# A change to a kernel

A Trainium2 kernel in raw Bass. Each change is traced through the code before it is run; then its result is given, and at the end why.

## The inputs

From the reference program:

~~~python
kernel_name = 'mk_conv_seq_d4_conv_nhwc256_r2_e030a0'
~~~

The reference program's inputs, by name, type and shape:

~~~text
x: float32 [4, 64, 128, 128]
L0_conv_w1: float32 [16, 64]
L0_conv_bn1_gamma: float32 [16]
L0_conv_bn1_beta: float32 [16]
L0_conv_bn1_mean: float32 [16]
L0_conv_bn1_var: float32 [16]
L0_conv_x_min: float32 [16, 4]
L0_conv_x_max: float32 [16, 4]
L0_conv_y_min: float32 [16, 4]
L0_conv_y_max: float32 [16, 4]
L0_conv_bn2_gamma: float32 [64]
L0_conv_bn2_beta: float32 [64]
L0_conv_bn2_mean: float32 [64]
L0_conv_bn2_var: float32 [64]
L1_conv_ln1_w: float32 [4, 64]
L1_conv_ln1_b: float32 [4, 64]
L1_conv_ln2_w: float32 [4, 64]
L1_conv_ln2_b: float32 [4, 64]
L1_conv_w1: float32 [4, 2, 64, 64]
L1_conv_w2: float32 [4, 2, 64, 64]
L1_conv_b1: float32 [4, 2, 64]
L1_conv_b2: float32 [4, 2, 64]
L1_conv_mlp_w1: float32 [4, 64, 256]
L1_conv_mlp_b1: float32 [4, 256]
L1_conv_mlp_w2: float32 [4, 256, 64]
L1_conv_mlp_b2: float32 [4, 64]
L2_conv_w1: float32 [16, 64]
L2_conv_bn1_gamma: float32 [16]
L2_conv_bn1_beta: float32 [16]
L2_conv_bn1_mean: float32 [16]
L2_conv_bn1_var: float32 [16]
L2_conv_x_min: float32 [16, 4]
L2_conv_x_max: float32 [16, 4]
L2_conv_y_min: float32 [16, 4]
L2_conv_y_max: float32 [16, 4]
L2_conv_bn2_gamma: float32 [64]
L2_conv_bn2_beta: float32 [64]
L2_conv_bn2_mean: float32 [64]
L2_conv_bn2_var: float32 [64]
L3_conv_w1: float32 [16, 64]
L3_conv_bn1_gamma: float32 [16]
L3_conv_bn1_beta: float32 [16]
L3_conv_bn1_mean: float32 [16]
L3_conv_bn1_var: float32 [16]
L3_conv_x_min: float32 [16, 4]
L3_conv_x_max: float32 [16, 4]
L3_conv_y_min: float32 [16, 4]
L3_conv_y_max: float32 [16, 4]
L3_conv_bn2_gamma: float32 [64]
L3_conv_bn2_beta: float32 [64]
L3_conv_bn2_mean: float32 [64]
L3_conv_bn2_var: float32 [64]
~~~

## The kernel

This version passes the check below. Parts that the changes do not touch are left out, as marked.

~~~python
from contextlib import ExitStack
import numpy as np
import concourse.bass as bass
from concourse import mybir
F32 = mybir.dt.float32
F16 = mybir.dt.float16
I32 = mybir.dt.int32
ALU = mybir.AluOpType
ACT = mybir.ActivationFunctionType
AX = mybir.AxisListType
P = 128
B, C = 4, 64
# ... lines 13 to 15 left out
L = 4
HID = 256
HC = HID // P
# ... lines 19 to 57 left out
def chain(eng, sem, count, ins):
    count[0] += 1
    ins.then_inc(sem, 1)
    eng.wait_ge(sem, count[0])
# ... lines 62 to 69 left out
def box_layer(nc, layer, const, w, turns, src, dst, zd, s_par, s_z_out):
    tag = f"box{layer}"
    par_before, z_before = layer * 16 * N_PAR, layer * 16 * UNITS // 4
    with ExitStack() as ctx:
# ... lines 74 to 77 left out
        def sem(name):
            return ctx.enter_context(nc.semaphore(f"{tag}_{name}"))
# ... lines 80 to 103 left out
        s_par1, s_var1, s_sqrt1, s_w1, s_bias1 = (sem(x) for x in ("par1", "var1", "sqrt1", "w1", "bias1"))
        s_par_c = sem("par_c")
        s_step, s_sqrt, s_var = (sem(x) for x in ("step", "sqrt", "var"))
        s_unit = [sem(f"unit{i}") for i in range(RING)]
        s_z_mm, s_z_dve, s_z_act = sem("z_mm"), sem("z_dve"), sem("z_act")
        s_z_first = [sem(f"z_first{b}") for b in range(B)]
        s_z_ld, s_x_ld = [sem(f"z_ld{i}") for i in range(3)], [sem(f"x_ld{i}") for i in range(3)]
        s_raw, s_clip, s_taps, s_bn2 = sem("raw"), sem("clip"), sem("taps"), sem("bn2")
        s_f1, s_h1, s_f2, s_pre, s_sum, s_relu = (sem(n) for n in ("f1", "h1", "f2", "pre", "sum", "relu"))
        s_out = [sem(f"out{i}") for i in range(4)]
        def bc(a):
            return a.partition_broadcast(P)
# ... lines 116 to 133 left out
        with nc.Block() as block:
            @block.sync
            def _(sp):
# ... lines 137 to 147 left out
                with nc.allow_non_contiguous_dma("small parameters"):
                    for i, n in enumerate(("bn1_gamma", "bn1_var")):
                        sp.dma_start(bn1r[:, i, :], bc(w[n])).then_inc(s_par1, 16)
                    for h in range(2):
                        sp.dma_start(w1t[h * C:(h + 1) * C, :], w["w1"].rearrange("k c -> c k")).then_inc(s_par1, 16)
# ... lines 153 to 178 left out
            def _(pool):
                par = [(bn2[:, i, :], bc(w[n])) for i, n in enumerate(("bn2_gamma", "bn2_beta", "bn2_mean", "bn2_var"))]
                for ax, names in enumerate((("p_max", "p_min"), ("q_max", "q_min"))):
                    for m, n in enumerate(names):
                        par.append((edges[:, ax, m, :], bc(w[n].rearrange("k n -> (k n)"))))
                par += [(delta[:, 0, :], const[DELTA_Z]), (delta[:, 1, :], const[DELTA]), (ident[:], const[IDENT])]
                assert len(par) == N_PAR
# ... lines 186 to 294 left out
            def _(act):
                with nc.allow_non_contiguous_dma("small parameters"):
                    for i, n in enumerate(("bn1_var", "bn1_gamma", "bn1_mean", "bn1_beta")):
                        act.dma_start(bn1c[:, i:i + 1], w[n].rearrange("(k a) -> k a", a=1).partition_broadcast(P // K)
# ... lines 299 to 400 left out
def box_rows(nc, layer, const, w, src, dst, zd, s_par, s_z_out):
# ... lines 402 to 404 left out
    with ExitStack() as ctx:
# ... lines 406 to 409 left out
        def sem(name):
            return ctx.enter_context(nc.semaphore(f"{tag}_{name}"))
# ... lines 412 to 433 left out
        s_par1, s_var1, s_sqrt1, s_w1, s_bias1 = (sem(n) for n in ("par1", "var1", "sqrt1", "w1", "bias1"))
        s_par_c = sem("par_c")
        s_step, s_sqrt, s_var = (sem(n) for n in ("step", "sqrt", "var"))
        s_image = [sem(f"image{t}") for t in range(UNITS)]
        s_turn, s_rows_dve, s_rows_act = sem("turn"), sem("rows_dve"), sem("rows_act")
        s_z_mm, s_z_dve, s_z_act = sem("z_mm"), sem("z_dve"), sem("z_act")
        s_z_ld = [sem(f"z_ld{i}") for i in range(3)]
        s_raw, s_clip, s_taps, s_bn2 = sem("raw"), sem("clip"), sem("taps"), sem("bn2")
        s_f1, s_h1, s_f2, s_pre, s_sum, s_relu = (sem(n) for n in ("f1", "h1", "f2", "pre", "sum", "relu"))
        s_out = [sem(f"out{i}") for i in range(4)]
        def bc(a):
            return a.partition_broadcast(P)
        with nc.Block() as block:
            @block.sync
            def _(sp):
                with nc.allow_non_contiguous_dma("small parameters"):
                    for i, n in enumerate(("bn1_gamma", "bn1_var")):
                        sp.dma_start(bn1r[:, i, :], bc(w[n])).then_inc(s_par1, 16)
                    for h in range(2):
                        sp.dma_start(w1t[h * C:(h + 1) * C, :], w["w1"].rearrange("k c -> c k")).then_inc(s_par1, 16)
# ... lines 454 to 473 left out
            def _(pool):
                par = [(bn2[:, i, :], bc(w[n])) for i, n in enumerate(("bn2_gamma", "bn2_beta", "bn2_mean", "bn2_var"))]
                for ax, names in enumerate((("p_max", "p_min"), ("q_max", "q_min"))):
                    for m, n in enumerate(names):
                        par.append((edges[:, ax, m, :], bc(w[n].rearrange("k n -> (k n)"))))
                par += [(delta[:, 0, :], const[DELTA_Z1]), (delta[:, 1, :], const[DELTA]), (ident[:], const[IDENT])]
                assert len(par) == N_PAR
# ... lines 481 to 583 left out
            def _(act):
                with nc.allow_non_contiguous_dma("small parameters"):
                    for i, n in enumerate(("bn1_var", "bn1_gamma", "bn1_mean", "bn1_beta")):
                        act.dma_start(bn1c[:, i:i + 1], w[n].rearrange("(k a) -> k a", a=1).partition_broadcast(P // K)
# ... lines 588 to 652 left out
                        pe.wait_ge(s_rows_act, 2 * u + 2)
                        pe.wait_ge(s_rows_dve, 2 * u + 2)
                        if u >= 2:
                            pe.wait_ge((s_z_dve, s_z_act)[u % 2], u // 2)
                        for j in range(4):
                            mm = nc.tensor.matmul(banks[z_banks[u % 2]][j * 2 * K:(j + 1) * 2 * K, :], w1bd[:],
                                                  rows[:, u % 2, j], start=True, stop=True)
                        mm.then_inc(s_z_mm, 1)
                def first(s):
                    k, b = divmod(s, B)
                    if b == 0:
                        pe.wait_ge(s_z_ld[k % 3], 16 * (k // 3 + 1))
                        pe.wait_ge(s_taps, k + 1)
                    if s >= 2:
                        pe.wait_ge(s_h1, s - 1)
                    nc.tensor.matmul(banks[s % 2][:], z[:, k % 3, b, :], taps[:, k % 3, 0].rearrange("p n i -> p (n i)"),
                                     start=True, stop=True).then_inc(s_f1, 1)
                def second(s):
                    k = s // B
                    if s == 1:
                        pe.wait_ge(s_z_dve, UNITS // 2)
                        pe.wait_ge(s_z_act, UNITS // 2)
                    if s >= 3:
                        pe.wait_ge(s_pre, s - 2)
                    pe.wait_ge(s_h1, s + 1)
                    for j in range(NB):
                        mm = nc.tensor.matmul(banks[2 + s % 3][:, j * P:(j + 1) * P], taps[:, k % 3, 1, j, :],
                                              half1[:, s % 2, j, :], start=True, stop=True)
                    mm.then_inc(s_f2, 1)
                first(0)
                for s in range(STEPS):
                    if s + 1 < STEPS:
                        first(s + 1)
                    second(s)
        clear(nc, [s_par1, s_par_c, s_var1, s_sqrt1, s_w1, s_bias1, s_step, s_sqrt, s_var, s_turn, s_rows_dve, s_rows_act,
                   s_z_mm, s_z_dve, s_z_act] + s_image + s_z_ld
                  + [s_raw, s_clip, s_taps, s_bn2, s_f1, s_h1, s_f2, s_pre, s_sum, s_relu] + s_out)
        nc.all_engine_barrier()
GROUPS_K = (K + 2) // 3
GROUP_STEPS = 3 * B
N_PAR = 4 + 4 + 3
N_CHUNK = 17
GROUPS = C // 4
HB = 8
BLOCKS = P // HB
SH = 2 * HB
LOADS = 4
# ... lines 700 to 706 stand in the diff
def image_of(n):
    return n // 8 * 2 + n % 2
def layer_of(n):
    return n // 2 % L
def fresh(n):
    return n < 0 or layer_of(n) == L - 1
def fresh_count(n):
    return sum(fresh(m) for m in range(-2, n) if m + 2 < RUNS)
U_INVERSE, U_FORWARD, U_SPECTRUM, U_BACKWARD, U_NEXT, U_END = 0, 4, 20, 39, 55, 59
REST_SLOTS = (3, 7, 17, 18)
FORWARD_SLOT, SPECTRUM_SLOT, BACKWARD_SLOT = 19, 23, 44
NEXT_SLOTS = (48, 49, 51, 53)
def parts_before(slot):
    if slot <= FORWARD_SLOT:
        return sum(slot > s for s in REST_SLOTS)
    if slot <= SPECTRUM_SLOT:
        return U_FORWARD + 4 * (slot - FORWARD_SLOT)
    if slot <= BACKWARD_SLOT:
        return min(U_SPECTRUM + slot - SPECTRUM_SLOT, U_BACKWARD)
    if slot <= NEXT_SLOTS[0]:
        return U_BACKWARD + 4 * (slot - BACKWARD_SLOT)
    return U_NEXT + sum(slot > s for s in NEXT_SLOTS)
def parts_in(q, s):
    return range(parts_before(4 * q + s), parts_before(4 * q + s + 1))
def chunk(i):
    return 1 if i == 0 else 4
def first_kw(i):
    return HALF if i == 0 else 4 * (i - 1)
def strip_row(k, u):
    return 112 - SH * k if u else SH * k
def block_row(q):
    return strip_row(q // 4, q // 2 % 2) + q % 2 * HB
def strip_pieces(k, u):
    if not u:
        return [(0, SH * k, SH)]
    return [(0, 113 - SH * k, SH)] if k else [(0, 113, SH - 1), (SH - 1, HALF, 1)]
def has_second(number):
    return 0 <= number < SETS * RUNS
def has_first(number):
    return 0 <= number < SETS * RUNS
FIRST_ROOT, END_ROOT = -7, SETS * RUNS - 1
def strips_of(r):
    if (r + 1) % SETS:
        order = ((1, 0, 3), (2, 0, 2), (1, 1, 1), (2, 1, 0))
    else:
        order = ((2, 0, 2), (1, 0, 1), (1, 1, 1), (2, 1, 0))
    return [(kind, u, lag) for kind, u, lag in order if (has_second(r + 1) if kind == 1 else has_first(r + 7))]
def strips_at(n, q):
    r = SETS * n + (q + 2) // 4
    lag = (1 - q) % 4
    return [(r, kind, u) for kind, u, at in strips_of(r) if at == lag] if FIRST_ROOT <= r < END_ROOT else []
def in_mag(r, kind, u):
    return (r + 1) % SETS == 0 and (kind, u) == (1, 1)
def squares_before(r, kind=None, u=None):
    n = sum(len(strips_of(m)) for m in range(FIRST_ROOT, r))
    return n if kind is None else n + [(k, v) for k, v, _ in strips_of(r)].index((kind, u))
# ... lines 763 to 785 left out
    elif j == 10:
        ins = V.scalar_tensor_tensor(out=total, in0=total, scalar=-0.5 * CUBIC ** 3, in1=v, op0=ALU.mult, op1=ALU.mult)
    else:
        ins = V.scalar_tensor_tensor(out=r, in0=total, scalar=1.5 * CUBIC, in1=r, op0=ALU.add, op1=ALU.mult)
    n[0] += 1
    return ins.then_inc(step, 1)
def afno_layers(nc, const, w, src, dst):
    with ExitStack() as ctx:
        def sb(name, shape, dtype=F32):
            return ctx.enter_context(nc.sbuf_tensor(f"a_{name}", shape, dtype))
        def sem(name):
            s = ctx.enter_context(nc.semaphore(f"a_{name}"))
            sems.append(s)
            return s
        def psum(name, cols=BANK):
            return ctx.enter_context(nc.psum_tensor(f"a_{name}", [P, cols], F32))
        sems = []
        wide = psum("wide", 2 * BANK)
        turned, result = psum("turned"), psum("result")
        bank = [psum(f"bank{i}") for i in range(4)]
        x = sb("x", [P, P, C])
        y = [sb(f"y{i}", [P, C, P]) for i in range(2)]
        g = sb("g", [P, KW, 2, C])
        iy = g[:].rearrange("p k r c -> p (k r c)")[:, 0:C * P].rearrange("p (h c) -> p h c", c=C)
        hidden = sb("hidden", [P, 2, HC, 2 * BANK])
        delta = sb("delta", [P, BANK])
        y2, yc = sb("y2", [P, 2, BANK]), sb("yc", [P, 2, BANK])
        sq = sb("sq", [P, SH, C])
        odd = sb("odd", [P, HB, C])
        upper = sb("upper", [P, C, SH])
        stage = sb("stage", [P, 2, SH, C])
        xf = sb("xf", [P, BANK])
        o1 = sb("o1", [P, BANK])
        o2 = sb("o2", [P, 3, 4, 2, C])
        mag = sb("mag", [P, 2, 4, 2, C])
        ends = sb("ends", [P, 2, 2, C])
        stat = sb("stat", [P, 4, SETS, 2, 2 * SH])
        ident, dft_w, dft_h, dft_hi, idft_e, idft_o, sym_e, sym_o = (
            sb(n, [P, P]) for n in ("ident", "dft_w", "dft_h", "dft_hi", "idft_e", "idft_o", "sym_e", "sym_o"))
        mix1_fold, mix2 = sb("mix1_fold", [P, L, P]), sb("mix2", [P, L, P])
        mix1_b, mix1_b0 = sb("mix1_b", [P, L]), sb("mix1_b0", [P, L])
        mix2_b = sb("mix2_b", [P, L, 2 * C])
        up_fold, up_b, up_b2 = sb("up_fold", [P, L, HID]), sb("up_b", [P, L, HC]), sb("up_b2", [P, L, HC])
        down, down_b = sb("down", [P, L, HC, C]), sb("down_b", [P, L])
        ln1, ln2 = sb("ln1", [P, L, 2]), sb("ln2", [P, L, 2])
        room = hidden[:].rearrange("p r j q -> p (r j q)")
        mix1, mix1_s = (room[:, i * L * P:(i + 1) * L * P].rearrange("p (l q) -> p l q", l=L) for i in range(2))
# ... lines 833 to 839 stand in the diff
        s_stage = sem("stage")
        s_step, s_act_step = sem("step"), sem("act_step")
        s_sq, s_sq_read, s_root, s_y, s_fold = (sem(n) for n in ("sq", "sq_read", "root", "y", "fold"))
        s_zero, s_fw, s_g_dve, s_g_act = (sem(n) for n in ("zero", "fw", "g_dve", "g_act"))
        s_fh, s_xf, s_mix1, s_o1, s_mix2, s_o2 = (sem(n) for n in ("fh", "xf", "mix1", "o1", "mix2", "o2"))
        s_mag, s_top, s_masked, s_sym, s_ends = (sem(n) for n in ("mag", "top", "masked", "sym", "ends"))
        s_ih, s_iy = sem("ih"), [sem("iy_dve"), sem("iy_act")]
        s_iw, s_odd, s_even, s_x, s_x_up = (sem(n) for n in ("iw", "odd", "even", "x", "x_up"))
        s_y2, s_tr, s_yc, s_up, s_hid, s_down, s_delta, s_back, s_res = (
            sem(n) for n in ("y2", "tr", "yc", "up", "hid", "down", "delta", "back", "res"))
        def four(a):
            return a.rearrange("p (a b) -> p a b", a=4)
        def rows(a):
            return a.rearrange("p (h c) -> p h c", c=C)
        def squares_of(r, kind, u):
            return mag[:].rearrange("p t k r c -> p (t k r) c") if in_mag(r, kind, u) else sq[:]
        def spilled(k, u, n):
            return 16 * (n + 1) * len(strip_pieces(k, u))
        def staged(k, u, n):
            i = fresh_count(n)
            return 16 * (SETS * i + k + 1 + (i + 1 if u else 0))
        def strip_of(n, k, u):
            row = strip_row(k, u)
            return stage[:, u] if fresh(n) else x[:, row:row + SH]
        def copy_spectrum(i, copy, negate, eng, step, count):
            ps, cs = four(bank[i % 4]), slice(4 * i, 4 * i + 4)
            re, im = ps[:, :, 0:KW].rearrange("p c k -> p k c"), ps[:, :, KW:P].rearrange("p c k -> p k c")
            copy(g[HALF:P, 1:KW - 1, 0, cs], im[HALF:P])
            chain(eng, step, count, negate(g[HALF:P, :, 1, cs], re[HALF:P]))
            copy(g[0:HALF + 1, :, 0, cs], re[0:HALF + 1])
            return copy(g[0:HALF + 1, 1:KW - 1, 1, cs], im[0:HALF + 1])
        def periods():
            for n in range(-2, RUNS + 1):
                for q in range(BLOCKS if n < RUNS else 2):
                    yield n, q
        def parts(n, q, s, inverse, forward, spectrum, backward):
            for u in parts_in(q, s):
                if u < U_FORWARD:
                    if 0 <= n < RUNS:
                        inverse(n, INVERSES // 2 + u)
                elif 0 <= n + 1 < RUNS:
                    if u < U_SPECTRUM:
                        forward(n + 1, u - U_FORWARD)
                    elif u < U_BACKWARD:
                        spectrum(n + 1, u - U_SPECTRUM)
                    elif u < U_NEXT:
                        backward(n + 1, u - U_BACKWARD)
                    else:
                        inverse(n + 1, u - U_NEXT)
        with nc.Block() as block:
# ... lines 890 to 976 left out
                    G.tensor_tensor(to, strip_of(n, k, u).rearrange("p h c -> p c h"), std.broadcast_to([P, C, SH]),
                                    ALU.mult).then_inc(s_y, 1)
                def fold(n, k, half):
                    number, m = SETS * (n + 2) + k, SH if k else SH - 1
                    yn, here = y[n % 2], slice(113 - SH * k, 113 - SH * k + m)
                    mirrored = slice(P - here.start, P - here.stop, -1)
                    if half == 0:
                        pool.wait_ge(s_y, 2 * number + 2)
                        if k == 0:
                            G.tensor_copy(yn[:, :, HALF:HALF + 1], upper[:, :, SH - 1:SH])
                        G.tensor_tensor(yn[:, :, here], yn[:, :, mirrored], upper[:, :, 0:m], ALU.subtract)
                    else:
                        G.tensor_tensor(yn[:, :, mirrored], yn[:, :, mirrored], upper[:, :, 0:m], ALU.add
                                        ).then_inc(s_fold, 1)
                def spectrum(n, t):
                    for j in ((t - 3,) if t < N_CHUNK + 1 else (t - 3, t - 2)):
                        if 0 <= j < N_CHUNK:
                            masked(n, j)
                def masked(n, j):
                    before, mask = N_CHUNK * n, mag[:, j % 2, :, 0]
                    kw, lo = first_kw(j), 1 if j < 2 else 0
                    pool.wait_ge(s_top, 2 * (before + j + 1))
                    if j < 2:
                        ins = G.tensor_tensor(ends[:, 1 - j], o2[:, j % 3, 0], mask[:, 0:1].broadcast_to([P, 2, C]), ALU.mult)
                    if j > 0:
                        for r in range(2):
                            to = slice(r * HALF + kw + lo, r * HALF + kw + 4)
                            ins = G.tensor_tensor(y[n % 2][:, :, to].rearrange("p c k -> p k c"), o2[:, j % 3, lo:4, r],
                                                  mask[:, lo:4], ALU.mult)
                    ins.then_inc(s_masked, 1)
                for n, q in periods():
                    Q = BLOCKS * n + q
                    m, k = (n, q // 4 - 1) if q >= 4 else (n - 1, SETS - 1)
                    comes = -2 <= m and m + 2 < RUNS
                    for s in range(4):
                        parts(n, q, s, inverse, other, spectrum, other)
                        if s == 0 and 0 <= Q + 2 < BLOCKS * RUNS:
                            normalise(Q + 2)
                        late = 1 if q == 10 else 0
                        if s - late in (0, 2) and comes:
                            if q % 4 == 2:
                                next_y(m, k, s // 2)
                            if q % 4 == 3:
                                fold(m, k, s // 2)
            @block.vector
            def _(dve):
# ... lines 1023 to 1029 stand in the diff
                    V.tensor_scalar(mix1_s[:, l], mix1[:, l], ln1[:, l, 0:1], None, ALU.mult)
                    V.tensor_scalar(up_s[:, l], up[:, l], ln2[:, l, 0:1], None, ALU.mult).then_inc(s_wscaled, 1)
                for l in range(L):
                    dve.wait_ge(s_wfold, l + 1)
                    V.tensor_copy(mix1_fold[:, l], bank[l][:, 0:P])
                    V.tensor_copy(up_fold[:, l], bank[l][:, P:P + HID])
                    V.scalar_tensor_tensor(out=mix1_b0[:, l:l + 1], in0=bank[l][:, P + HID:P + HID + 1], scalar=float(P),
                                           in1=mix1_b[:, l:l + 1], op0=ALU.mult, op1=ALU.add)
                    V.tensor_tensor(up_b2[:, l], bank[l][:, P + HID + 1:P + HID + 1 + HC], up_b[:, l], ALU.add
                                    ).then_inc(s_wready, 1)
                def inverse(n, j):
                    ev, od = rows(bank[2 * (j % 2)]), rows(bank[2 * (j % 2) + 1])
                    here, lo, m = slice(HB * j, HB * j + HB), 120 - HB * j, HB if j else HB - 1
                    if j % 2 == 0:
                        for u in range(2):
                            dve.wait_ge(s_reload[j + u], spilled(j // 2, u, n))
                    dve.wait_ge(s_iw, INVERSES * n + j + 1)
                    V.tensor_tensor(x[:, here], ev, x[:, here], ALU.add)
                    V.tensor_tensor(x[:, lo:lo + m], ev[:, ::-1][:, 0:m], x[:, lo:lo + m], ALU.add).then_inc(s_even, 1)
                    dve.wait_ge(s_even, INVERSES * n + j + 1)
                    dve.wait_ge(s_odd, INVERSES * n + j + 1)
                    row = slice(HB * j + HB - m, HB * j + HB)
                    V.tensor_tensor(x[:, row], od[:, 0:m][:, ::-1], x[:, row], ALU.add).then_inc(s_x, 1)
                def forward(n, i):
                    if i % 2 == 0:
                        if i == 0:
                            if n:
                                dve.wait_ge(s_iw, INVERSES * n)
                            V.memset(g[0:HALF, 0:KW:KW - 1, 1, :], 0.0)
                            V.memset(g[HALF:P, 0:KW:KW - 1, 0, :], 0.0).then_inc(s_zero, 1)
                            dve.wait_ge(s_zero, 2 * n + 1)
                        dve.wait_ge(s_fw, GROUPS * n + i + 1)
                        copy_spectrum(i, V.tensor_copy, lambda o, a: V.tensor_scalar(o, a, -1.0, None, ALU.mult),
                                      dve, s_step, count).then_inc(s_g_dve, 1)
                def spectrum(n, t):
                    m1, before = y[n % 2], N_CHUNK * n
                    if t == 0:
                        dve.wait_ge(s_g_dve, GROUPS // 2 * (n + 1))
                        dve.wait_ge(s_g_act, GROUPS // 2 * (n + 1))
                        V.memset(g[HALF:HALF + 1, 0:KW:KW - 1, 1, :], 0.0).then_inc(s_zero, 1)
                    j = t - 2
                    if 0 <= j < N_CHUNK:
                        k = chunk(j)
                        dve.wait_ge(s_mix2, before + j + 1)
                        if j >= 3:
                            dve.wait_ge(s_masked, before + j - 2)
                        V.tensor_tensor(o2[:, j % 3, 0:k].rearrange("p k r c -> p k (r c)"), four(bank[3])[:, 0:k],
                                        mix2_b[:, layer_of(n), None, :].broadcast_to([P, k, P]), ALU.add
# ... lines 1078 to 1090 left out
                    dve.wait_ge(s_top, 2 * (before + j) + 1)
                    V.tensor_scalar(top[:, 0:k], top[:, 0:k], THR, None, ALU.is_gt).then_inc(s_top, 1)
                def backward(n, i):
                    if i % 2 == 0:
                        dve.wait_ge(s_ih, GROUPS * n + i + 1)
                        V.tensor_copy(iy[:, :, 4 * i:4 * i + 4], four(bank[i % 4]).rearrange("p c h -> p h c")
                                      ).then_inc(s_iy[0], 1)
                def residual(i):
                    row = block_row(i % BLOCKS)
                    dve.wait_ge(s_back, i + 1)
                    V.tensor_tensor(x[:, row:row + HB], rows(result), x[:, row:row + HB], ALU.add).then_inc(s_res, 1)
                def sum_up(r, kind, u):
                    if kind == 1:
                        n, k = divmod(r + 1, SETS)
                        dve.wait_ge((s_x, s_x_up)[u], INVERSES * n + 2 * k + 2)
                        row = strip_row(k, u)
                        strip = x[:, row:row + SH]
                    else:
                        n, k = divmod(r + 7, SETS)
                        n -= 2
                        if fresh(n):
                            dve.wait_ge(s_stage, 2 * (SETS * fresh_count(n) + k) + u + 1)
                        else:
                            dve.wait_ge(s_res, BLOCKS * n + 4 * k + 2 * u + 2)
                        strip = strip_of(n, k, u)
                    i = squares_before(r, kind, u)
                    V.tensor_reduce(stat[:, 0, r % SETS, kind - 1, u * SH:(u + 1) * SH], strip, AX.X, ALU.add)
                    dve.wait_ge(s_sq, i + 1)
                    V.tensor_reduce(stat[:, 1, r % SETS, kind - 1, u * SH:(u + 1) * SH], squares_of(r, kind, u), AX.X, ALU.add
                                    ).then_inc(s_sq_read, 1)
                def root(r, js):
                    lo, hi = 0 if has_second(r + 1) else 1, 2 if has_first(r + 7) else 1
                    if js[0] == 0:
                        dve.wait_ge(s_sq_read, squares_before(r + 1))
                        if has_second(r - 3):
                            dve.wait_ge(s_y2, 4 * (r - 3) + 4)
                        if has_first(r + 3):
                            dve.wait_ge(s_y, 2 * (r + 3) + 2)
                    for j in js:
                        root_step(nc, dve, s_step, count, lambda p: stat[:, p, r % SETS, lo:hi, :], j)
                        if j == ROOT_STEPS - 1:
                            dve.wait_ge(s_step, count[0])
                            dve.sem_inc(s_root, 1)
                for n, q in periods():
                    Q, r = BLOCKS * n + q, SETS * n + q // 4
                    parts(n, q, 0, inverse, forward, spectrum, backward)
                    if 0 <= Q - 2 < BLOCKS * RUNS:
# ... lines 1138 to 1152 stand in the diff
                A = nc.scalar.activation
# ... lines 1154 to 1180 stand in the diff
                    A(odd[:].rearrange("p h c -> p (h c)"), bank[2 * (j % 2) + 1][:], ACT.Copy).then_inc(s_odd, 1)
                def forward(n, i):
                    if i % 2 == 1:
                        if i == 1:
                            act.wait_ge(s_zero, 2 * n + 1)
                        act.wait_ge(s_fw, GROUPS * n + i + 1)
                        copy_spectrum(i, lambda o, a: A(o, a, ACT.Copy), lambda o, a: A(o, a, ACT.Copy, scale=-1.0),
                                      act, s_act_step, count).then_inc(s_g_act, 1)
                def spectrum(n, t):
                    before, l = N_CHUNK * n, layer_of(n)
                    j = t - 1
                    if 0 <= j < N_CHUNK:
                        cols = chunk(j) * P
                        if j == 0:
                            act.wait_ge(s_wready, l + 1)
                        act.wait_ge(s_mix1, before + j + 1)
                        if j >= 1:
                            act.wait_ge(s_mix2, before + j)
                        first = 0
                        if j == 1:
                            A(o1[:, 0:1], bank[2][:, 0:1], ACT.Relu, bias=mix1_b0[:, l:l + 1])
                            first = 1
                        A(o1[:, first:cols], bank[2][:, first:cols], ACT.Relu, bias=mix1_b[:, l:l + 1]
                          ).then_inc(s_o1, 1)
                    if t < N_CHUNK:
                        cols = chunk(t) * P
                        act.wait_ge(s_fh, before + t + 1)
                        if t >= 1:
                            act.wait_ge(s_mix1, before + t)
                        A(xf[:, 0:cols], bank[0][:, 0:cols], ACT.Copy).then_inc(s_xf, 1)
                def magnitude(n, t):
                    before, j = N_CHUNK * n, t - 2
                    if 0 <= j < N_CHUNK:
                        k = chunk(j)
                        act.wait_ge(s_o2, before + j + 1)
                        if j == 0 and n:
                            act.wait_ge(s_sq_read, squares_before(SETS * (n - 1) - 1, 1, 1) + 1)
                        if j >= 2:
                            act.wait_ge(s_masked, before + j - 1)
                        A(mag[:, j % 2, 0:k], o2[:, j % 3, 0:k], ACT.Abs).then_inc(s_mag, 1)
                def other(n, i):
                    pass
                def backward(n, i):
                    if i % 2 == 1:
                        act.wait_ge(s_ih, GROUPS * n + i + 1)
                        A(iy[:, :, 4 * i:4 * i + 4], four(bank[i % 4]).rearrange("p c h -> p h c"), ACT.Copy
                          ).then_inc(s_iy[1], 1)
                def gelu(i, j):
                    l = layer_of(i // BLOCKS)
                    act.wait_ge(s_up, HC * i + j + 1)
                    if j == 0 and i >= 2:
                        act.wait_ge(s_down, i - 1)
                    A(hidden[:, i % 2, j], wide[:], ACT.Gelu, bias=up_b2[:, l, j:j + 1]).then_inc(s_hid, 1)
                def operand(i):
                    act.wait_ge(s_tr, i + 1)
                    if i >= 2:
                        act.wait_ge(s_up, HC * (i - 1))
                    A(yc[:, i % 2], turned[:], ACT.Copy).then_inc(s_yc, 1)
                def mlp_delta(i):
                    l = layer_of(i // BLOCKS)
                    act.wait_ge(s_down, i + 1)
                    if i >= 1:
                        act.wait_ge(s_back, i)
                    A(delta[:], result[:], ACT.Identity, bias=down_b[:, l:l + 1]).then_inc(s_delta, 1)
                def square(r, kind, u):
                    if kind == 1:
                        n, k = divmod(r + 1, SETS)
                        act.wait_ge((s_x, s_x_up)[u], INVERSES * n + 2 * k + 2)
                        row = strip_row(k, u)
                        strip = x[:, row:row + SH]
                    else:
                        n, k = divmod(r + 7, SETS)
                        n -= 2
                        if fresh(n):
                            act.wait_ge(s_stage, 2 * (SETS * fresh_count(n) + k) + u + 1)
                        else:
                            act.wait_ge(s_res, BLOCKS * n + 4 * k + 2 * u + 2)
                        strip = strip_of(n, k, u)
                    i = squares_before(r, kind, u)
# ... lines 1260 to 1266 stand in the diff
                    if k == 0:
                        act.wait_ge(s_raw[n % 2], 16 * LOADS * (fresh_count(n) // 2 + 1))
                    if number:
                        act.wait_ge(s_y, 2 * number - 2 + u + 1)
                    if fresh_count(n) or k:
                        act.wait_ge(s_stage_out[u], staged(k - 1, u, n) if k else 16 * (SETS + u) * fresh_count(n))
                    for a, h, m in strip_pieces(k, u):
                        ins = A(stage[:, u, a:a + m], y[n % 2][:, :, h:h + m].rearrange("p c h -> p h c"), ACT.Copy)
                    ins.then_inc(s_stage, 1)
                for n, q in periods():
                    Q = BLOCKS * n + q
                    mlp = 0 <= Q < BLOCKS * RUNS
                    if mlp:
                        gelu(Q, 0)
                    if q % 4 == 3 and n + 2 < RUNS and fresh(n):
                        fill_stage(n, q // 4, 0)
                    parts(n, q, 0, inverse, forward, spectrum, backward)
                    if 0 <= Q + 1 < BLOCKS * RUNS:
                        operand(Q + 1)
                    parts(n, q, 0, other, other, magnitude, other)
                    if q != 12:
                        for strip in strips_at(n, q):
                            square(*strip)
                    parts(n, q, 1, inverse, forward, spectrum, backward)
                    if q == BACKWARD_SLOT // 4 - 1:
# ... lines 1292 to 1297 stand in the diff
                    if 0 <= Q - 1 < BLOCKS * RUNS:
                        mlp_delta(Q - 1)
                    parts(n, q, 2, other, other, magnitude, other)
# ... lines 1301 to 1307 stand in the diff
                        if -2 <= m and m + 2 < RUNS and fresh(m):
                            fill_stage(m, k, 1)
            @block.tensor
            def _(pe):
                M = nc.tensor.matmul
                pe.wait_ge(s_const, 16 * 9)
                for l in range(L):
                    pe.wait_ge(s_wscaled, 2 * l + 2)
                    M(bank[l][:, 0:P], centre, mix1_s[:, l], start=True, stop=True)
                    M(bank[l][:, P:P + HID], centre, up_s[:, l], start=True, stop=True)
                    M(bank[l][:, P + HID:P + HID + 1], mix1[0:C, l], ln1[0:C, l, 1:2], start=True, stop=True)
                    for j in range(HC):
                        mm = M(bank[l][:, P + HID + 1 + j:P + HID + 2 + j], up[0:C, l, j * P:(j + 1) * P], ln2[0:C, l, 1:2],
                               start=True, stop=True)
                    mm.then_inc(s_wfold, 1)
                def inverse(n, j):
                    if j == 0:
                        pe.wait_ge(s_iy[0], GROUPS // 2 * (n + 1))
                        pe.wait_ge(s_iy[1], GROUPS // 2 * (n + 1))
                    elif j >= 2:
                        pe.wait_ge(s_x, INVERSES * n + j - 1)
                    ev, od = bank[2 * (j % 2)], bank[2 * (j % 2) + 1]
                    low = P - HB - HB * j + 1
                    M(ev[:], idft_e[:], iy[:, HB * j:HB * j + HB], start=True, stop=True)
                    if j == 0:
                        M(od[:, (HB - 1) * C:], idft_e[:], iy[:, HALF:HALF + 1], start=True, stop=True)
                    high = min(low + HB, P)
                    M(od[:, 0:(high - low) * C], idft_o[:], iy[:, low:high], start=True, stop=True).then_inc(s_iw, 1)
                def forward(n, i):
                    if i == 0:
                        pe.wait_ge(s_fold, SETS * (n + 1))
                        if n:
                            pe.wait_ge(s_x, INVERSES * n - 1)
                        else:
                            pe.wait_ge(s_wready, L)
                    if i == 2 and n:
                        pe.wait_ge(s_x, INVERSES * n)
                    if i >= 4:
                        pe.wait_ge((s_g_dve, s_g_act)[i % 2], GROUPS // 2 * n + i // 2 - 1)
                    for c in range(4):
                        mm = M(bank[i % 4][:, c * P:(c + 1) * P], y[n % 2][:, 4 * i + c, :], dft_w[:], start=True, stop=True)
                    mm.then_inc(s_fw, 1)
                def spectrum(n, t):
                    before, l = N_CHUNK * n, layer_of(n)
                    j = t - 2
                    if 0 <= j < N_CHUNK:
                        pe.wait_ge(s_o1, before + j + 1)
                        if j >= 1:
                            pe.wait_ge(s_o2, before + j)
                        for k in range(chunk(j)):
                            mm = M(bank[3][:, k * P:(k + 1) * P], o1[:, k * P:(k + 1) * P], mix2[:, l],
# ... lines 1359 to 1391 left out
                def mlp_up(i, j):
                    l = layer_of(i // BLOCKS)
                    pe.wait_ge(s_yc, i + 1)
                    if i or j:
                        pe.wait_ge(s_hid, HC * i + j)
# ... lines 1397 to 1401 left out
                def mlp_down(i):
                    l = layer_of(i // BLOCKS)
                    pe.wait_ge(s_hid, HC * (i + 1))
                    if i:
                        pe.wait_ge(s_res, i)
                    for j in range(HC):
                        for half in range(2):
                            mm = M(result[half * C:(half + 1) * C, :], down[:, l, j, :],
                                   hidden[:, i % 2, j, half * BANK:(half + 1) * BANK], start=j == 0, stop=j == HC - 1)
# ... lines 1411 to 1442 left out
LAYER_INPUTS = {
    "L0_conv": ["w1", "bn1_gamma", "bn1_beta", "bn1_mean", "bn1_var", "x_min", "x_max", "y_min", "y_max",
                "bn2_gamma", "bn2_beta", "bn2_mean", "bn2_var"],
    "L1_conv": ["ln1_w", "ln1_b", "ln2_w", "ln2_b", "w1", "w2", "b1", "b2", "mlp_w1", "mlp_b1", "mlp_w2", "mlp_b2"],
}
LAYER_INPUTS["L2_conv"] = LAYER_INPUTS["L3_conv"] = LAYER_INPUTS["L0_conv"]
def build(nc, ins, out):
    const = ins["constants"]
    part = {t: {n: ins[f"{t}_{n}"] for n in names} for t, names in LAYER_INPUTS.items()}
    def scratch(name, shape):
        return nc.dram_tensor(name, shape, F32, kind="Internal").ap()
# ... lines 1454 to 1471 left out
def kernel(**inputs):
# ... lines 1473 to 1478 left out
    aps = {n: nc.dram_tensor(f"in_{n}", a.shape, mybir.dt.from_np(a.dtype), kind="ExternalInput").ap()
           for n, a in arrays.items()}
    out = nc.dram_tensor("out", (B, C, P, P), F32, kind="ExternalOutput").ap()
# ... lines 1482 to 1484 left out
~~~

## The check

Each version is built for the chip and then run in the instruction-level simulator with its race detector on. The run must end, and the outputs must be finite and agree with the reference within bounds. A version can fail by a data race, a semaphore race, a deadlock, NaN or inf, wrong values, a read of memory that it has not written, or a refusal by the build. The simulator fills memory that was never written with NaN and refuses most reads of bytes that still belong to an earlier tile. The race detector takes semaphore waits and drains, with what follows from them, as order. Queue order serves between TensorE's matmuls and transposes, except in the row-tile case below; on another engine it does not order a compute instruction's write after an earlier compute instruction's read, whatever the distance. It also counts as data races, when nothing orders them, two engines on one PSUM bank and 32-partition quadrant, reads included; two matmuls from different row tiles of one tiling mode into one bank and quadrant; and two Pool instructions in which different Q7 cores both read or both write the same 16 partitions, the cores being counted from each operand's start partition. A wait on an engine's compute instruction covers its earlier compute instructions. Most reads of SBUF or PSUM bytes last written under another tensor's name are refused, padding included.

## Change 1, to the kernel above

~~~diff
--- before.py
+++ after.py
@@ -700,7 +700,7 @@
 INVERSES = HALF // HB
 SETS = 4
 RUNS = B * L
-N_WLOAD = 22
+N_WLOAD = 25
 RSQRT_GUESS = 0x5F3759DF
 CUBIC = 3.0 / 8.0
 ROOT_STEPS = 12
@@ -833,7 +833,7 @@
         up, up_s = (room[:, (2 + 2 * i) * L * P:(4 + 2 * i) * L * P].rearrange("p (l q) -> p l q", l=L) for i in range(2))
         centre = room[:, 6 * L * P:6 * L * P + P]
         s_const, s_wscaled, s_wfold, s_wready = (sem(n) for n in ("const", "wscaled", "wfold", "wready"))
-        s_w = [sem(f"w{i}") for i in range(L)]
+        s_w = sem("w")
         s_raw = [sem(f"raw{i}") for i in range(2)]
         s_spill, s_reload = [sem(f"spill{i}") for i in range(8)], [sem(f"reload{i}") for i in range(8)]
         s_stage_out = [sem(f"stage_out{i}") for i in range(2)]
@@ -1023,7 +1023,8 @@
                 count = [0]
                 V = nc.vector
                 for l in range(L):
-                    dve.wait_ge(s_w[l], 16 * N_WLOAD)
+                    if l == 0:
+                        dve.wait_ge(s_w, 16 * N_WLOAD)
                     V.tensor_scalar(mix2[C:P, l, 0:C], mix2[C:P, l, 0:C], -1.0, None, ALU.mult)
                     V.tensor_scalar(mix1[C:P, l, 0:C], mix1[C:P, l, 0:C], -1.0, None, ALU.mult).then_inc(s_wscaled, 1)
                     dve.wait_ge(s_wscaled, 2 * l + 1)
@@ -1138,15 +1139,15 @@
                         residual(Q - 2)
                     for s in range(1, 4):
                         parts(n, q, s, inverse, forward, spectrum, backward)
-                        if s == (3 if q in (5, 12) else 1):
-                            for strip in strips_at(n, q):
+                        if s == (3 if q == 5 else 1):
+                            for strip in (strips_at(n, 12)[1:] if q == 13 else []) + strips_at(n, q)[:1]:
                                 sum_up(*strip)
                         if FIRST_ROOT <= r < END_ROOT:
-                            if q in (1, 13) and s == 1:
+                            if q == 1 and s == 1:
                                 root(r, range(ROOT_STEPS))
-                            if (q, s) in ((5, 3), (9, 2)):
+                            if (q, s) in ((5, 3), (9, 2), (13, 2)):
                                 root(r, range(ROOT_STEPS // 2))
-                            if (q, s) in ((6, 1), (9, 3)):
+                            if (q, s) in ((6, 1), (9, 3), (14, 1)):
                                 root(r, range(ROOT_STEPS // 2, ROOT_STEPS))
             @block.scalar
             def _(act):
@@ -1154,27 +1155,30 @@
                 count = [0]
                 with nc.allow_non_contiguous_dma("small weights"):
                     act.dma_start(centre, const[CENTRE]).then_inc(s_const, 16)
-                    for l in range(L):
-                        loads = []
-                        for t, n in ((mix1, "w1"), (mix2, "w2")):
-                            for i in range(2):
-                                for j in range(2):
-                                    loads.append((t[i * C:(i + 1) * C, l, j * C:(j + 1) * C], w[n][l, (i + j) % 2]))
-                        for t, n in ((ln1, "ln1"), (ln2, "ln2")):
-                            for i in range(2):
-                                loads.append((t[i * C:(i + 1) * C, l, 0:1], w[n + "_w"][l].rearrange("(c a) -> c a", a=1)))
-                            loads.append((t[0:C, l, 1:2], w[n + "_b"][l].rearrange("(c a) -> c a", a=1)))
-                        loads.append((mix1_b[:, l:l + 1], w["b1"][l].rearrange("r (c a) -> (r c) a", a=1)))
-                        loads.append((mix2_b[:, l], w["b2"][l].rearrange("r c -> (r c)").partition_broadcast(P)))
+                    loads = []
+                    for t, n in ((mix1, "w1"), (mix2, "w2")):
                         for i in range(2):
-                            loads.append((up[i * C:(i + 1) * C, l], w["mlp_w1"][l]))
-                        loads.append((up_b[:, l], w["mlp_b1"][l].rearrange("(j p) -> p j", p=P)))
-                        loads.append((down[:, l], w["mlp_w2"][l].rearrange("(j p) c -> p j c", p=P)))
+                            for j in range(2):
+                                loads.append((t[i * C:(i + 1) * C, :, j * C:(j + 1) * C],
+                                              w[n][:, (i + j) % 2].rearrange("l c d -> c l d")))
+                    for t, n in ((ln1, "ln1"), (ln2, "ln2")):
                         for i in range(2):
-                            loads.append((down_b[i * C:(i + 1) * C, l:l + 1], w["mlp_b2"][l].rearrange("(c a) -> c a", a=1)))
-                        assert len(loads) == N_WLOAD
-                        for o, i in loads:
-                            act.dma_start(o, i).then_inc(s_w[l], 16)
+                            loads.append((t[i * C:(i + 1) * C, :, 0], w[n + "_w"].rearrange("l c -> c l")))
+                        loads.append((t[0:C, :, 1], w[n + "_b"].rearrange("l c -> c l")))
+                    for i in range(2):
+                        loads.append((mix1_b[i * C:(i + 1) * C, :], w["b1"][:, i].rearrange("l c -> c l")))
+                    for i in range(2):
+                        loads.append((up[i * C:(i + 1) * C], w["mlp_w1"].rearrange("l c q -> c l q")))
+                    for j in range(HC):
+                        loads.append((up_b[:, :, j], w["mlp_b1"][:, j * P:(j + 1) * P].rearrange("l p -> p l")))
+                        loads.append((down[:, :, j], w["mlp_w2"][:, j * P:(j + 1) * P].rearrange("l p c -> p l c")))
+                    for i in range(2):
+                        loads.append((down_b[i * C:(i + 1) * C, :], w["mlp_b2"].rearrange("l c -> c l")))
+                    loads.append((mix2_b[:].rearrange("p l q -> p (l q)"),
+                                  w["b2"].rearrange("l r c -> (l r c)").partition_broadcast(P)))
+                    assert len(loads) == N_WLOAD
+                    for o, i in loads:
+                        act.dma_start(o, i).then_inc(s_w, 16)
                 def inverse(n, j):
                     act.wait_ge(s_iw, INVERSES * n + j + 1)
                     act.wait_ge(s_x_up, INVERSES * n + j)
@@ -1260,7 +1264,7 @@
                     if in_mag(r, kind, u):
                         act.wait_ge(s_masked, N_CHUNK * (n + 1))
                     elif i:
-                        act.wait_ge(s_sq_read, i)
+                        act.wait_ge(s_sq_read, i - ((kind, u) == (2, 1) and in_mag(r, 1, 1) and has_second(r + 1)))
                     A(squares_of(r, kind, u), strip, ACT.Square).then_inc(s_sq, 1)
                 def fill_stage(n, k, u):
                     number = SETS * (n + 2) + k
@@ -1292,6 +1296,9 @@
                         parts(n, q, 1, other, other, magnitude, other)
                     if mlp:
                         gelu(Q, 1)
+                    if q == 12:
+                        for strip in strips_at(n, q)[:1]:
+                            square(*strip)
                     if q != BACKWARD_SLOT // 4 - 1:
                         parts(n, q, 1, other, other, magnitude, other)
                     parts(n, q, 2, inverse, forward, spectrum, backward)
@@ -1301,7 +1308,7 @@
                     parts(n, q, 3, inverse, forward, spectrum, backward)
                     parts(n, q, 3, other, other, magnitude, other)
                     if q == 12:
-                        for strip in strips_at(n, q):
+                        for strip in strips_at(n, q)[1:]:
                             square(*strip)
                     if q % 4 == 0:
                         m, k = (n, q // 4 - 1) if q else (n - 1, SETS - 1)
~~~

### Trace

**1. Hunks in order.**
- `N_WLOAD` goes from 22 to 25.
- `s_w` becomes one semaphore instead of L.
- DVE set-up waits on `s_w` once, at l == 0.
- DVE loop: strips `(1,0)` and `(1,1)` of q = 12 are summed at (12,1) and (13,1) instead of (12,3). The root of q = 13 splits into (13,2) and (14,1). Touches `stat`, `s_sq_read`, `s_root`, `s_step`.
- ACT loads: one DMA covers all layers of a weight slice.
- `square`: the wait on `s_sq_read` is lowered by one for some `(2,1)` strips. Touches `sq`, `mag`.
- ACT loop: q = 12 squares its first strip after `gelu(Q, 1)` and the rest at the end.

**2. Load count.** mix1 and mix2 give 2·2·2 = 8; ln1 and ln2 give 2·3 = 6 (14); mix1_b 2 (16); up 2 (18); up_b and down 2·HC = 4 (22); down_b 2 (24); mix2_b 1 (25). The assertion holds, and the target 16·25 = 400 is exactly the total of all increments, so no partial set of DMAs can meet it.

**3. Load shapes.** The old indexing `w[n][l, (i + j) % 2]` gives a [64,64] piece, so `w[n][:, x]` is [4,64,64] and becomes c l d = [64,4,64], matching `t[i*C:(i+1)*C, :, j*C:(j+1)*C]`.
- `ln` pieces: [64,4] on both sides.
- `b1[:, i]` to c l lands on partition i·64 + c, as the old `(r c)` did.
- `up`: [64,4,256].
- `up_b[:, :, j]`: [128,4] from columns j·128 on, equal to the old `(j p) -> p j`.
- `down[:, :, j]`: [128,4,64].
- `mix2_b` flattened: [128,512] from 4·2·64 = 512 elements.

Partitions come from dim 0 everywhere and later dims step along the row, as the Trainium skill asks. The 4-byte runs stand inside `allow_non_contiguous_dma`; the largest load has 512 short runs, far below the descriptor limit per engine. Destinations are disjoint.

**4. Does the single wait cover every reader?** DVE waits for 400 before its first `V.tensor_scalar(mix2...)`, so later layers on DVE follow. PE reads `ln1`, `mix1`, `up` after `pe.wait_ge(s_wscaled, 2 * l + 2)`, raised by DVE after that wait. ACT reads `mix1_b` after `s_wready`, and `down_b` after `s_down`, which follows PE. `mix2_b` is read on DVE itself. Nothing reads a weight outside that chain in the printed lines. Pool and sync lines are partly left out; no printed line there names `s_w`.

**5. Which strips sit at q = 12?** `strips_at` gives r = 4n+3 and lag (1−12)%4 = 1. Since (r+1)%4 = 0, the order is (2,0) at q = 11, (1,0) and (1,1) at q = 12, (2,1) at q = 13. Every other lag holds at most one strip, so `[:1]` drops nothing elsewhere. `has_second(r+1)` admits both kind-1 strips or neither. Edges: n = −2 gives r = −5 and no strip at q = 12; n = −1 gives r = −1 and both; n = 15 gives r = 63, not below END_ROOT, so none. In all cases DVE sums (2,0), (1,0), (1,1), (2,1), the order ACT squares them, so the counts `i + 1` agree.

**6. Is x ready for the earlier (1,0)?** It waits on `s_x` ≥ 8(n+1)+2, that is, inverses 0 and 1 of run n+1. NEXT_SLOTS 48 and 49 are (12,0) and (12,1). DVE runs `parts(n, q, 1, ...)` before the sum, and ACT issues its own `inverse` part of slot 49, which feeds `s_odd`, before the square. Rows 0..15 are complete by then. Later writers of those rows are DVE itself, which waits on `s_sq` in `sum_up`.

**7. Can (12,1) lock up?** DVE stops in `sum_up(1,0)` until ACT passes `gelu(Q, 1)`. That needs PE's `mlp_up(Q, 1)`, which waits on `s_yc` Q+1 and `s_hid` 2Q+1, both earlier on ACT. PE's loop order is left out. The next DVE results still missing are inverse 2 and `residual(Q-1)`. PE `inverse(n+1, 2)` asks `s_x` only for inverse 0, and inverse 3 (slot 53) only for inverse 1. `mlp_down(Q-1)` asks `s_res` ≥ Q−1, given by `residual(Q-2)` at the top of q = 12. Nothing printed points forward, so no cycle forms.

**8. Is the lowered wait safe for sq?** For (2,1) of r = 4n+3 the new target is i−1, which counts (2,0) and (1,0) of this r and all before. The strip left out is (1,1), whose squares are in `mag` by `in_mag`. The last user of `sq` is (1,0), and its `tensor_reduce` increments `s_sq_read` to i−1 on completion. So the write at q = 13 follows the read. Without a second, the term is False and the full i is asked. The next square, (1,0) of r+1 at q = 14, waits for the full i.

**9. Is mag held longer a hazard?** (1,1) is written after `s_masked` ≥ 17·(run+1) and now read at (13,1). The next `mag` writer, `magnitude` at j = 0, waits on `squares_before(SETS * (n - 1) - 1, 1, 1) + 1`, exactly that sum. Closed.

**10. Sums at (13,1).** (1,1) was squared at the end of ACT's q = 12. (2,1) is squared at q = 13 before s = 1: its strip needs `s_res` ≥ 16n+12, which is `residual(11)` at DVE's top of q = 13, or in fresh runs the `fill_stage(n, 2, 1)` at the end of q = 12. That fill needs `s_y` for number 4n+9, produced at q = 10 from the root finished at (9,3). Neither waits on DVE past (13,1).

**11. The split root.** At (13,2) `root` waits for `squares_before(r + 1)`, met at (13,1). Both halves have r = 4n+3, since 13//4 = 14//4. Between them comes only the sum of r+1 at (14,1), into another `stat` slot. `s_root` stays in order: (1,1), (6,1), (9,3), (14,1). With the second half js[0] is 6, as in the existing splits.

**12. Does the later root starve Pool?** `normalise(Q + 2)` at q = 14, s = 0 needs this root and blocks until (14,1). DVE needs before that `residual(Q-2)` and the sum of (1,0) for r+1. That square needs `s_x` ≥ 8(n+1)+4 (inverse 3 at slot 53) and follows ACT's `operand(Q+1)`, whose block was normalised at q = 13. No Pool result of (14,0) is required. `next_y(n, 2)` at q = 14 uses first number 4n+10 = r+7, after the same root; the fill at ACT q = 15 then follows.

**13. Weighing.** No fault was found. The riskiest new access is the (2,1) square overwriting `sq` with the lowered target; it is closed by `s_sq_read` from `sum_up(1,0)` together with `in_mag` for (1,1). The remaining doubt is PE's hidden loop order around the new stop at (12,1). The forecast is a pass.

Verdict before the run: it passes the check (chance of passing: 86 in 100).

### Result

The version passed the check. It also gave the right result on a Trainium2 chip.

## Why change 1 passed

A near version deadlocked:

~~~text
DeadlockException: Deadlock detected!
simulate(): machine quiescent with 27 timeline(s) still parked — deadlock:
  core 0 I-12980: parked on SemWait { wait: SyncWait { sync_type: semaphore, id: 178, ant_name: Some("a_sq_read"), wait_mode: sem_ge_imm, wait_value: Some(15), wait_reg: None }, receive_overhead_ns: 8 }
  core 0 I-20634: parked on SemWait { wait: SyncWait { sync_type: semaphore, id: 205, ant_name: Some("a_y2"), wait_mode: sem_ge_imm, wait_value: Some(1), wait_reg: None }, receive_overhead_ns: 29 }
[cut]
~~~

From that version to this one:

~~~diff
--- before.py
+++ after.py
@@ -1265,5 +1265,5 @@
                         act.wait_ge(s_masked, N_CHUNK * (n + 1))
                     elif i:
-                        act.wait_ge(s_sq_read, i)
+                        act.wait_ge(s_sq_read, i - ((kind, u) == (2, 1) and in_mag(r, 1, 1) and has_second(r + 1)))
                     A(squares_of(r, kind, u), strip, ACT.Square).then_inc(s_sq, 1)
                 def fill_stage(n, k, u):
~~~

The easiest place to break is `square` for `(2, 1)` at q = 13. On ACT it stands before `parts(n, q, 1, ...)`, whose slot 53 holds inverse 3, the source of `s_odd`. On DVE the sum of `(1, 1)` now comes at (13, 1), through `strips_at(n, 12)[1:] if q == 13`, after DVE's own inverse 3, which waits on `s_odd`.

With the full target `i`, ACT waits for the sum of `(1, 1)`, DVE waits for ACT's inverse 3, and ACT cannot reach it. Each engine runs its stream in order, so this is a cycle; that follows from the code.

The near version has exactly that wait. Its message parks on `a_sq_read` at 15. For r = -1, `squares_before(-1)` is 6·2 = 12, and `(2, 1)` is fourth in order, so i = 15: the match is exact. The `a_y2` wait at 1 is likely downstream; the message names no pair.

The passing line asks for 14, which the sum of `(1, 0)` at (12, 1) supplies. It is also safe for memory: the omitted strip, `(1, 1)`, keeps its squares in `mag` by `in_mag`, so the last reader of `sq` is `(1, 0)`. Before the change the full target was harmless because both sums stood at (12, 3).

The trace in hindsight. Step 8 decided the memory side: the lowered target still covers the last reader of `sq`. The trace never saw why the target had to be lowered. Step 10 found the `(2, 1)` strip ready, but did not set ACT's wait against inverse 3 and `s_odd`, so the deadlock risk was closed without its reason.

Step 11 is false: "Between them comes only the sum of r+1". `residual(Q - 2)` at the top of q = 14 also runs between the halves whenever its guard holds; it leaves `stat` alone.

Step 6 is too narrow where it says that later writers of those rows "are DVE itself". The wait `dve.wait_ge(s_reload[j + u], spilled(j // 2, u, n))` before the adds into `x` points to reload transfers into the same strips; their lines are left out, and the trace did not follow them.

Steps 7 and 12 rested partly on left-out lines, the tensor engine's loop order and the body of `normalise`. The result settles the doubt about the stop at (12, 1), on the simulator and in the chip run.

To carry over. When a consumer's work is moved later in one engine's stream, recheck every producer wait that counts it: ask whether the waiting engine still owes, further down its own stream, something the moved work needs first, and whether the wait counts a strip held in another buffer.
